# A change to a kernel

A Trainium2 kernel in raw Bass. Each change is traced through the code before it is run; then its result is given, and at the end why.

## The inputs

From the reference program:

~~~python
kernel_name = 'mk_adj_ffn_d2_adj_r2_13e86f'
~~~

The reference program's inputs, by name, type and shape:

~~~text
x: float32 [128, 128, 128]
adj: int32 [128, 128]
L0_gnn_W: float32 [128, 128]
L0_gnn_a: float32 [256, 1]
L0_ffn_gamma: float32 [128]
L0_ffn_beta: float32 [128]
L0_ffn_Wr: float32 [128, 8]
L0_ffn_br: float32 [8]
L0_ffn_W1: float32 [8, 128, 256]
L0_ffn_b1: float32 [8, 256]
L0_ffn_W2: float32 [8, 256, 128]
L0_ffn_b2: float32 [8, 128]
L1_gnn_W: float32 [128, 128]
L1_gnn_a: float32 [256, 1]
L1_ffn_router_w: float32 [32, 128]
L1_ffn_router_b: float32 [32]
L1_ffn_W1: float32 [32, 128, 32]
L1_ffn_b1: float32 [32, 32]
L1_ffn_W2: float32 [32, 32, 128]
L1_ffn_b2: float32 [32, 128]
~~~

## The kernel

This version passes the check below. Parts that the changes do not touch are left out, as marked.

~~~python
from contextlib import ExitStack
import concourse.bass as bass
from concourse import mybir
F32 = mybir.dt.float32
F32R = mybir.dt.float32r
BF16 = mybir.dt.bfloat16
I32 = mybir.dt.int32
U32 = mybir.dt.uint32
ALU = mybir.AluOpType
ACT = mybir.ActivationFunctionType
AX = mybir.AxisListType
P = 128
NGRAPH = 128
G = 4
T = G * P
NGROUP = NGRAPH // G
E0, H0 = 8, 256
C0 = H0 // P
E1, H1 = 32, 32
NCH = E1 * H1 // P
SLOTS = 8
assert E0 == SLOTS and NCH == SLOTS
EPS = 1e-5
SLOPE = (0.2, 0.01)
MASKED = -1e30
LAG = dict(A=0, a=1, B=2, C=3, D=4, E=5, e=6, F=7, M=8, O=9)
NITER = NGROUP + LAG["O"]
NTURN = NGROUP + LAG["F"] - LAG["C"]
FIRST = 12
class At:
    def __init__(self, j, p, lag, total=NGROUP):
        self.j, self.p, self.lag, self.total = j, p, lag, total
        self.n = 2 * j + (p - lag)
        self.fixed = isinstance(j, int)
    @property
    def par(self):
        return (self.p - self.lag) % 2
    @property
    def half(self):
        return self.j + (self.p - self.lag) // 2
    def live(self):
        return not self.fixed or 0 <= self.n < self.total
    def before(self, k):
        return At(self.j, self.p, self.lag + k, self.total)
    def count(self, per, k):
        if not self.fixed:
            return per * self.n + k
        if self.n < 0:
            return None
        return per * self.total if self.n >= self.total else per * self.n + k
def stages(j, p):
    at = {k: At(j, p, lag) for k, lag in LAG.items()}
    at["W"] = At(j, p, LAG["C"], NTURN)
    return at
def program(nc, x, adj, W_0, a_0, gamma, beta, Wr, br, W1_0, b1_0, W2_0, b2_0,
            W_1, a_1, rw, rb, W1_1, b1_1, W2_1, b2_1, out):
    ctx = ExitStack()
    with ctx:
        def sb(name, shape, dt=F32):
            return ctx.enter_context(nc.sbuf_tensor(name, shape, dt))
        def pb(name):
            return ctx.enter_context(nc.psum_tensor(name, [P, T], F32))
        sems = {}
        def sem(name):
            if name not in sems:
                sems[name] = ctx.enter_context(nc.semaphore(name))
            return sems[name]
        def after(eng, name, g, per=1, k=1):
            v = g.count(per, k)
            if v is not None:
                eng.wait_ge(sem(name), v)
        def settle():
            nc.vector.memset(spare[:, :], 0.0)
        WCOL = 3 * E1
        NWB = 4
        ident = sb("ident", [P, P])
        identb = sb("identb", [P, P], BF16)
        mask = [sb(f"mask{l}", [P, P], BF16) for l in range(2)]
        Wg = [sb(f"Wg{l}", [P, P + 1]) for l in range(2)]
        wa = sb("wa", [P, 2, 2])
        ones = sb("ones", [P, P])
        wa2rep = [sb(f"wa2rep{l}", [P, P]) for l in range(2)]
        gcol = sb("gcol", [P, 1])
        bcol = sb("bcol", [P, 1])
        b1col = sb("b1col", [P, E0 * C0])
        b1row = sb("b1row", [E0 * C0, P])
        wr_sb = sb("wr_sb", [P, E0])
        brow = sb("brow", [P, E0])
        rw_row = sb("rw_row", [E1, P])
        rwT = sb("rwT", [P, E1])
        rbrow = sb("rbrow", [P, E1])
        iota_i = sb("iota_i", [P, E1], I32)
        iota = sb("iota", [P, E1])
        spare = sb("spare", [P, 1])
        eps = sb("eps", [P, G])
        neghalf = sb("neghalf", [P, G])
        w1hi = sb("w1hi", [P, E0 * H0], F32R)
        w1lo = sb("w1lo", [P, E0 * H0], F32R)
        w2hi = sb("w2hi", [P, E0 * C0, P], F32R)
        w2lo = sb("w2lo", [P, E0 * C0, P], F32R)
        b2col = sb("b2col", [P, E0])
        b2row = sb("b2row", [E0, P])
        v1hi = sb("v1hi", [P, E1 * H1], F32R)
        v1lo = sb("v1lo", [P, E1 * H1], F32R)
        v2hi = sb("v2hi", [P, NCH, P], F32R)
        v2lo = sb("v2lo", [P, NCH, P], F32R)
        c2 = sb("c2", [64, P], F32R)
        sel = sb("sel", [WCOL, E1 * H1], F32R)
        x0 = [sb(f"x0_{p}", [P, G, P]) for p in range(2)]
        x0k = [sb(f"x0k_{p}", [P, G, P]) for p in range(2)]
        x1 = [sb(f"x1_{p}", [P, G, P]) for p in range(2)]
        x2 = [sb(f"x2_{p}", [P, G, P]) for p in range(2)]
        prT = {k: sb(f"prT{k}", [P, T]) for k in "BF"}
        st = {k: sb(f"st{k}", [P, G, 6]) for k in "ACEF"}
        mv = {k: sb(f"mv{k}", [P, G, 2]) for k in "ACEF"}
        ve = {k: sb(f"ve{k}", [P, G]) for k in "ACEF"}
        rs = {k: sb(f"rs{k}", [P, G]) for k in "ACEF"}
        v2t = sb("v2t", [P, 4, G])
        xn = {k: sb(f"xn{k}", [P, G, P]) for k in "AE"}
        xn["C"], xn["F"] = xn["A"], xn["E"]
        xnT = {k: sb(f"xnT{k}", [P, T]) for k in "ACEF"}
        hg = {k: [sb(f"hg{k}{p}", [P, G, P]) for p in range(2)] for k in "AE"}
        s1 = {k: sb(f"s1{k}", [P, G]) for k in "AE"}
        tt = {k: sb(f"tt{k}", [P, G, P]) for k in "AE"}
        em = {k: sb(f"em{k}", [P, G]) for k in "AE"}
        sc = {k: sb(f"sc{k}", [P, G, P]) for k in "AE"}
        pr = {k: sb(f"pr{k}", [P, G, P]) for k in "BF"}
        rsum = {k: sb(f"rsum{k}", [P, G]) for k in "BF"}
        rinv = {k: sb(f"rinv{k}", [P, G]) for k in "BF"}
        z = {k: sb(f"z{k}", [P, G, P]) for k in "BF"}
        zneg = sb("zneg", [P, G, P])
        xhi = {k: [sb(f"xhi{k}{p}", [P, T], F32R) for p in range(2)] for k in "CF"}
        xlo = {k: [sb(f"xlo{k}{p}", [P, T], F32R) for p in range(2)] for k in "CF"}
        lg = {"C": sb("lgC", [P, G, E0]), "F": sb("lgF", [P, G, E1])}
        top = {k: sb(f"top{k}", [P, G, 8]) for k in "CF"}
        idx = {k: sb(f"idx{k}", [P, G, 8], U32) for k in "CF"}
        idf = {k: sb(f"idf{k}", [P, G, 2]) for k in "CF"}
        dif = sb("dif", [P, G])
        th = sb("th", [P, G])
        w01 = sb("w01", [P, 2, G])
        oh2 = sb("oh2", [P, 2, G, E0])
        ohw = sb("ohw", [P, 2, G, E0])
        wb = [sb(f"wb{s}", [P, T]) for s in range(NWB)]
        x1n = sb("x1n", [P, G, P])
        wo = sb("wo", [P, G, P])
        woT = [sb(f"woT{p}", [WCOL, T], F32R) for p in range(2)]
        wT = sb("wT", [P, T])
        with ExitStack() as early:
            def raw(name, shape, dt=F32):
                return early.enter_context(nc.sbuf_tensor(name, shape, dt))
            v1raw = raw("v1raw", [P, E1 * H1])
            v2raw = raw("v2raw", [P, NCH, P])
            selraw = raw("selraw", [WCOL, E1 * H1])
            selhi = raw("selhi", [WCOL, E1 * H1], F32R)
            c2raw = raw("c2raw", [64, P])
            c2hi = raw("c2hi", [64, P], F32R)
            w1raw = raw("w1raw", [P, E0 * H0])
# ... lines 158 to 169 left out
        hhi = [[sb(f"hhi{s}{c}", [P, T], F32R) for c in range(C0)] for s in range(2)]
        hlo = [[sb(f"hlo{s}{c}", [P, T], F32R) for c in range(C0)] for s in range(2)]
        ym = [sb(f"ym{s}", [P, T]) for s in range(2)]
        acc = [sb(f"acc{p}", [P, T]) for p in range(2)]
        ZB = [pb("Z0"), pb("Z1")]
        YB = pb("Y")
        OB = pb("O")
        TP0 = pb("TP0")
        TP1 = pb("TP1")
        HB = pb("H")
        SB = pb("S")
        TPB = dict(A=TP0, B=TP0, C=TP0, E=TP1, F=TP1)
        def g4(t):
            return t[:, :].rearrange("p (g f) -> p g f", g=G)
        def each(body):
            def run(eng, before={}):
                for i in range(FIRST):
                    if i in before:
                        before[i]()
                    body(i // 2, i % 2)
                with eng.Fori(FIRST // 2, NGROUP // 2) as j:
                    for p in range(2):
                        body(j, p)
                for i in range(NGROUP, NITER):
                    body(i // 2, i % 2)
            return run
        def h3(k):
            return (HB if k == "A" else TP1)[:, 0:(G - 1) * (P + 1)].rearrange("p (g f) -> p g f", g=G - 1)
        def h4(k):
            n = "AE".index(k) * (P + 1)
            return TP0[:, n:n + P + 1]
        def half_bank(s, c):
            return ZB[(s + c) % 2]
        def chunk_bank(s):
            return ZB[s % 2]
        def l2_done(eng, g, s):
            if s >= 2:
                after(eng, "d_l2", g, E0, s - 1)
            else:
                after(eng, "d_l2", g.before(1), E0, E0 + s - 1)
        def m2_done(eng, g, s):
            if s >= 2:
                after(eng, "m_l2", g, NCH, s - 1)
            else:
                after(eng, "m_l2", g.before(1), NCH, NCH + s - 1)
        NGRAPHIN, NMIXIN, NMIX2IN = 5, 10, 4
        wrows = nc.dram_tensor("wrows", [2, E0, T], F32, kind="Internal").ap()
        xg = x.rearrange("(n g) t f -> n t g f", g=G)
        og = out.rearrange("(n g) t f -> n t g f", g=G)
        block = ctx.enter_context(nc.Block())
        @block.sync
        def _(sp):
            def graph_const(dst, src):
                sp.dma_start(dst, src).then_inc(sem("graph_in"), 16)
            def mix_const(dst, src):
                sp.dma_start(dst, src).then_inc(sem("mix_in"), 16)
            def mix2_const(dst, src):
                sp.dma_start(dst, src).then_inc(sem("mix2_in"), 16)
            graph_const(adj_i[:, :], adj)
            graph_const(Wg[0][:, 0:P], W_0)
            graph_const(Wg[1][:, 0:P], W_1)
            for l, a in enumerate((a_0, a_1)):
                graph_const(arow[:, l, :, :], a.rearrange("(o k f) u -> o k (f u)", o=1, k=2).broadcast_to([P, 2, P]))
            def load_first():
                mix_const(b1row[:, :], b1_0.rearrange("e (c p) -> (e c) p", c=C0))
                mix_const(b2row[:, :], b2_0)
                mix_const(rw_row[:, :], rw)
                mix_const(gcol[:, :], gamma.rearrange("(p u) -> p u", u=1))
                mix_const(bcol[:, :], beta.rearrange("(p u) -> p u", u=1))
                mix_const(wr_sb[:, :], Wr)
                mix_const(brow[:, :], br.rearrange("(u e) -> u e", u=1).broadcast_to([P, E0]))
                mix_const(rbrow[:, :], rb.rearrange("(u e) -> u e", u=1).broadcast_to([P, E1]))
                mix_const(w1raw[:, :].rearrange("p (e h) -> p e h", e=E0), W1_0.rearrange("e d h -> d e h"))
                mix_const(w2raw[:, :, :], W2_0.rearrange("e (c p) d -> p (e c) d", c=C0))
            def load_second():
                mix2_const(v1raw[:, :].rearrange("p (e h) -> p e h", e=E1), W1_1.rearrange("e d h -> d e h"))
                mix2_const(v2raw[:, :, :], W2_1.rearrange("(c q) h d -> (q h) c d", c=NCH))
                for r in range(2):
                    mix2_const(c2raw[32 * r:32 * r + 32, :], b2_1)
                for r in range(2):
                    sp.dma_start(selraw[32 * r:32 * r + 32, :].rearrange("e (f h) -> e f h", f=E1),
                                 b1_1.rearrange("e (u h) -> e u h", u=1).broadcast_to([E1, E1, H1])).then_inc(sem("b1_in"), 16)
            def load(g):
                if g.before(2).live():
                    sp.wait_ge(sem(f"kept{g.par}"), 16 * g.half)
                sp.dma_start(x0[g.par][:, :, :], xg[g.n]).then_inc(sem(f"x0_in{g.par}"), 16)
            def spread(g, e):
                if e == 0:
                    after(sp, "w_out", g, 16, 16)
                elif e >= NWB:
                    after(sp, "ym", g, E0, e - NWB + 1)
                elif e >= 2:
                    after(sp, "ym", g.before(1), E0, E0 + e - NWB + 1)
                sp.dma_start(wb[e % NWB][:, :], wrows[g.par, e:e + 1, :].broadcast_to([P, T])).then_inc(sem(f"wb_in{e % NWB}"), 16)
            @each
            def body(j, p):
                g = At(j, p, LAG["A"])
                if g.live():
                    load(g)
                D = At(j, p, LAG["D"])
                if D.live():
                    after(sp, "woT", At(j, p, LAG["D"], NTURN))
                    sp.dma_start(wrows[D.par, :, :], wT[WCOL:WCOL + E0, :]).then_inc(sem("w_out"), 16)
                    for e in range(NWB):
                        spread(D, e)
                g = At(j, p, LAG["a"])
                if g.live():
                    if g.before(2).live():
                        after(sp, "x1", g.before(2))
                    else:
                        after(sp, "xnA", g)
                    sp.dma_start(x0k[g.par][:, :, :], x0[g.par][:, :, :]).then_inc(sem(f"kept{g.par}"), 16)
                if D.live():
                    spread(D, NWB)
                g = At(j, p, LAG["O"])
                if g.live():
                    after(sp, "fin", g)
                    sp.dma_start(og[g.n], fin[g.par][:, :, :]).then_inc(sem(f"stored{g.par}"), 16)
                if D.live():
                    for e in range(NWB + 1, E0):
                        spread(D, e)
            body(sp, {3: load_first, 5: load_second})
            for p in range(2):
                sp.wait_ge(sem(f"stored{p}"), 16 * (NGROUP // 2))
        @block.gpsimd
        def _(pool):
            pool.memset(neghalf[:, :], -0.5)
            pool.memset(eps[:, :], EPS)
            pool.memset(ident[:, :], 0.0).then_inc(sem("zeroed"), 1)
            pool.wait_ge(sem("zeroed"), 1)
            pool.affine_select(out=ident[:, :], in_=ident[:, :], compare_op=ALU.not_equal, fill=1.0, base=0,
                               pattern=[[-1, P]], channel_multiplier=1).then_inc(sem("ident"), 1)
            pool.iota(iota_i[:, :], pattern=[[1, E1]], base=0, channel_multiplier=0).then_inc(sem("iota"), 1)
            def bias_rows():
                pool.wait_ge(sem("b1_in"), 32)
                pool.wait_ge(sem("masked"), 1)
                pool.wait_ge(sem("iota"), 1)
                for r in range(3):
                    if r:
                        pool.wait_ge(sem("sel_raw"), r)
                    part = selraw[32 * r:32 * r + 32, :].rearrange("e (f h) -> e f h", f=E1)
                    pool.affine_select(out=part, in_=part, compare_op=ALU.is_equal, fill=0.0, base=0,
                                       pattern=[[-1, E1], [0, H1]], channel_multiplier=1).then_inc(sem("sel_raw"), 1)
                pool.wait_ge(sem("sel_raw"), 3)
            def first_lo():
                pool.wait_ge(sem("w_hi"), 2)
                pool.tensor_tensor(w2lo[:, :, :], w2raw[:, :, :], w2hi[:, :, :].bitcast(F32),
                                   ALU.subtract).then_inc(sem("w2_lo"), 1)
            def second_lo():
                pool.wait_ge(sem("v_hi"), 1)
                pool.tensor_tensor(v1lo[:, :], v1raw[:, :], v1hi[:, :].bitcast(F32), ALU.subtract)
                pool.tensor_tensor(v2lo[:, :, :], v2raw[:, :, :], v2hi[:, :, :].bitcast(F32),
                                   ALU.subtract).then_inc(sem("v_lo"), 1)
            def rstd(k, g):
                after(pool, f"moments{k}", g)
                pool.tensor_tensor(ve[k][:, :], mv[k][:, :, 1], eps[:, :], ALU.add).then_inc(sem(f"var_eps{k}"), 1)
                after(pool, f"var_eps{k}", g)
                if k != "C":
                    after(pool, f"xn{k}", g.before(1))
                    pool.tensor_tensor(rs[k][:, :], ve[k][:, :], neghalf[:, :], ALU.pow).then_inc(sem(f"rstd{k}"), 1)
                    return
                c = [v2t[:, n, :] for n in range(4)]
                pool.tensor_tensor(c[0], ve[k][:, :], neghalf[:, :], ALU.pow).then_inc(sem("second"), 1)
                after(pool, "second", g, 5, 1)
                pool.tensor_tensor(c[1], c[0], c[0], ALU.mult).then_inc(sem("second"), 1)
                after(pool, "second", g, 5, 2)
                pool.tensor_tensor(c[2], c[1], mv[k][:, :, 1], ALU.mult).then_inc(sem("second"), 1)
                after(pool, "second", g, 5, 3)
                pool.tensor_tensor(c[1], c[2], eps[:, :], ALU.add).then_inc(sem("second"), 1)
                after(pool, "second", g, 5, 4)
                pool.tensor_tensor(c[3], c[1], neghalf[:, :], ALU.pow).then_inc(sem("second"), 1)
                after(pool, "second", g, 5, 5)
                after(pool, f"xn{k}", g.before(1))
                pool.tensor_tensor(rs[k][:, :], c[0], c[3], ALU.mult).then_inc(sem(f"rstd{k}"), 1)
            def round_rest(k, g):
                after(pool, f"xhi{k}", g)
                user, n = ("d_l1", E0 * C0) if k == "C" else ("m_l1", NCH)
                after(pool, user, g.before(2), n, n)
                pool.tensor_tensor(xlo[k][g.par][:, :], xnT[k][:, :], xhi[k][g.par][:, :].bitcast(F32),
                                   ALU.subtract).then_inc(sem(f"xlo{k}"), 1)
            @each
            def body(j, p):
                at = stages(j, p)
                for s in range(SLOTS):
                    g = at["D"]
                    if g.live():
                        after(pool, "hhi1", g, E0, s + 1)
                        l2_done(pool, g, s)
                        pool.tensor_tensor(hlo[s % 2][1][:, :], hid[s % 2][1][:, :], hhi[s % 2][1][:, :].bitcast(F32),
                                           ALU.subtract).then_inc(sem("hlo1"), 1)
                    for k, slot in (("C", 2), ("F", 4), ("E", 5)):
                        if s == slot and at[k].live():
                            rstd(k, at[k])
                    if s == 6 and at["F"].live():
                        round_rest("F", at["F"])
                    g, e = (at["D"].before(1), SLOTS - 1) if s == 0 else (at["D"], s - 1)
                    if g.live() and e >= 1:
                        after(pool, "ym", g, SLOTS, e + 1)
                        if e >= 2:
                            after(pool, "ysum", g, SLOTS - 1, e - 1)
                        to = acc[g.par]
                        pool.tensor_tensor(to[:, :], to[:, :], ym[e % 2][:, :], ALU.add).then_inc(sem("ysum"), 1)
                    if s == 0 and at["A"].live():
                        rstd("A", at["A"])
                    if s == 5 and at["a"].live():
                        g = at["a"]
                        after(pool, "rowmaxA", g)
                        pool.tensor_tensor(sc["A"][:, :, :], sc["A"][:, :, :], em["A"][:, :].unsqueeze(2).broadcast_to([P, G, P]),
                                           ALU.subtract).then_inc(sem("scoreA"), 1)
                    if s == 6 and at["C"].live():
                        round_rest("C", at["C"])
                    g = at["C"]
                    if s == 3 and g.live():
                        after(pool, "x1", g)
                        after(pool, "x2", g.before(2))
                        pool.tensor_tensor(x1[g.par][:, :, :], x1n[:, :, :], ones[:, :].unsqueeze(1).broadcast_to([P, G, P]),
                                           ALU.mult).then_inc(sem("x1c"), 1)
            body(pool, {4: first_lo, 6: bias_rows, 7: second_lo})
        @block.scalar
        def _(act):
            def xT_out(k, g):
                after(act, f"xn_ps{k}", g)
                if k in "AE":
                    after(act, f"s_ps{k}", g.before(1))
                else:
                    after(act, f"lg_ps{k}", g.before(1))
                    after(act, f"xlo{k}", g.before(1))
                if k == "C":
                    act.activation(xnT[k][:, :], TPB[k][:, :], ACT.Identity, scale=gcol[:, 0:1],
                                   bias=bcol[:, 0:1]).then_inc(sem(f"xnT{k}"), 1)
                else:
                    act.activation(xnT[k][:, :], TPB[k][:, :], ACT.Copy).then_inc(sem(f"xnT{k}"), 1)
            def round_rows(k, g):
                after(act, f"xnT{k}", g)
                user, n = ("d_l1", E0 * C0) if k == "C" else ("m_l1", NCH)
                after(act, user, g.before(2), n, n)
                act.activation(xhi[k][g.par][:, :], xnT[k][:, :], ACT.Copy).then_inc(sem(f"xhi{k}"), 1)
            def h_out(k, g):
                after(act, f"h_ps{k}", g)
                after(act, f"att_ps{'B' if k == 'A' else 'F'}", g.before(2))
                act.activation(hg[k][g.par][:, 0:G - 1, :], h3(k)[:, :, 0:P], ACT.Copy)
                act.activation(hg[k][g.par][:, G - 1, :], h4(k)[:, 0:P], ACT.Copy).then_inc(sem(f"h{k}"), 1)
            def prT_out(k, g):
                after(act, f"pr_ps{k}", g)
                after(act, f"att_ps{k}", g.before(1))
                act.activation(prT[k][:, :], TP1[:, :], ACT.Copy).then_inc(sem(f"prT{k}"), 1)
            def exps(at):
                for k, src in (("F", "E"), ("B", "A")):
                    g = at[k]
                    if g.live():
                        after(act, f"score{src}", g)
                        after(act, f"pr_ps{k}", g.before(1))
                        after(act, f"rsum{k}", g.before(1))
                        act.activation(pr[k][:, :, :], sc[src][:, :, :], ACT.Exp).then_inc(sem(f"pr{k}"), 1)
                g = at["C"]
                if g.live():
                    after(act, "zneg", g)
                    act.activation(zneg[:, :, :], zneg[:, :, :], ACT.Exp).then_inc(sem("eneg"), 1)
            @each
            def body(j, p):
                at = stages(j, p)
                for s in range(SLOTS):
                    g = at["D"]
                    if g.live():
                        for c in range(C0):
                            n = C0 * s + c
                            after(act, "d_l1", g, E0 * C0, n + 1)
                            if s >= 2:
                                after(act, f"hlo{c}", g, E0, s - 1)
                            else:
                                after(act, f"hlo{c}", g.before(1), E0, E0 + s - 1)
                            act.activation(hid[s % 2][c][:, :], half_bank(s, c)[:, :], ACT.Gelu,
# ... lines 442 to 451 left out
                    g = at["M"].before(1)
                    if s == 0 and g.live():
                        after(act, "m_l2", g, NCH, NCH)
                        after(act, "out_ps", g.before(1))
# ... lines 456 to 458 left out
                    if s == 1:
                        for k in "ae":
                            after(act, f"s1{k.upper()}", at[k])
                        for k in "ae":
                            if at[k].live():
                                h_out(k.upper(), at[k])
                    if s == 2 and at["A"].live():
                        xT_out("A", at["A"])
                    if s == 2 and at["F"].live():
                        prT_out("F", at["F"])
                    if s == 4:
# ... lines 470 to 473 left out
                    if s == 5:
                        if at["C"].live():
                            round_rows("C", at["C"])
                        if at["F"].live():
                            xT_out("F", at["F"])
                    if s == 6 and at["F"].live():
                        round_rows("F", at["F"])
                    if s == 6 and at["C"].live():
                        after(act, "dif", at["C"])
                        act.activation(th[:, :], dif[:, :], ACT.Tanh, scale=0.5).then_inc(sem("tanh"), 1)
# ... lines 484 to 495 left out
            def round_weights():
                act.wait_ge(sem("mix_in"), 16 * NMIXIN)
                act.activation(w1hi[:, :], w1raw[:, :], ACT.Copy).then_inc(sem("w_hi"), 1)
                act.activation(w2hi[:, :, :], w2raw[:, :, :], ACT.Copy).then_inc(sem("w_hi"), 1)
            def round_second():
                act.wait_ge(sem("mix2_in"), 16 * NMIX2IN)
                act.activation(v1hi[:, :], v1raw[:, :], ACT.Copy)
                act.activation(v2hi[:, :, :], v2raw[:, :, :], ACT.Copy).then_inc(sem("v_hi"), 1)
            def columns():
                act.wait_ge(sem("cols"), 1)
            body(act, {3: round_weights, 4: columns, 6: round_second})
        @block.vector
        def _(dve):
            steps = [0]
            def link(ins):
                steps[0] += 1
                ins.then_inc(sem("setup_v"), 1)
                dve.wait_ge(sem("setup_v"), steps[0])
# ... lines 514 to 521 left out
            for l in range(2):
                dve.tensor_scalar(mask[l][:, :], adj_m[:, l, :], -MASKED, None, ALU.mult)
            link(dve.reduce_sum(wa[:, :, :], wprod[:, :, :, :], AX.X))
            for l in range(2):
                dve.tensor_copy(Wg[l][:, P:P + 1], wa[:, l, 0:1])
                dve.tensor_scalar(wa2rep[l][:, :], ones[:, :], wa[:, l, 1:2], None, ALU.mult)
            dve.wait_ge(sem("ident"), 1)
            dve.tensor_copy(identb[:, :], ident[:, :]).then_inc(sem("graph_consts"), 1)
            def mask_rows():
                dve.memset(selraw[64:WCOL, :], MASKED).then_inc(sem("masked"), 1)
                dve.wait_ge(sem("iota"), 1)
                dve.tensor_copy(iota[:, :], iota_i[:, :])
            def columns():
                dve.wait_ge(sem("cols_ps"), 1)
                dve.tensor_copy(rwT[:, :], YB[:, 0:E1])
                dve.tensor_copy(b2col[:, :], YB[:, E1 + E0 * C0:E1 + E0 * C0 + E0])
                dve.tensor_copy(b1col[:, :], YB[:, E1:E1 + E0 * C0]).then_inc(sem("cols"), 1)
            def first_weights():
                dve.wait_ge(sem("w_hi"), 1)
                dve.tensor_tensor(w1lo[:, :], w1raw[:, :], w1hi[:, :].bitcast(F32), ALU.subtract).then_inc(sem("w1_lo"), 1)
                columns()
            def biases():
                dve.wait_ge(sem("sel_raw"), 3)
                dve.wait_ge(sem("mix2_in"), 16 * NMIX2IN)
                dve.tensor_copy(c2hi[:, :], c2raw[:, :])
                link(dve.tensor_copy(selhi[:, :], selraw[:, :]))
                dve.tensor_copy(c2[0:32, :], c2hi[0:32, :].bitcast(F32))
                dve.tensor_tensor(c2[32:64, :], c2raw[32:64, :], c2hi[32:64, :].bitcast(F32), ALU.subtract)
                dve.tensor_copy(sel[0:32, :], selhi[0:32, :].bitcast(F32))
                dve.tensor_tensor(sel[32:64, :], selraw[32:64, :], selhi[32:64, :].bitcast(F32), ALU.subtract)
                dve.tensor_copy(sel[64:WCOL, :], selhi[64:WCOL, :].bitcast(F32)).then_inc(sem("biases"), 1)
            def biases_and_weights():
                biases()
                dve.wait_ge(sem("v_lo"), 1)
            def stats(k, g, xin):
                for n in range(G):
                    last = dve.bn_stats(st[k][:, n, :], xin[:, n, :])
                last.then_inc(sem(f"stats{k}"), 1)
                after(dve, f"stats{k}", g)
                after(dve, f"rstd{k}", g.before(1))
                settle()
                for n in range(G):
                    last = dve.bn_aggr(mv[k][:, n, :], st[k][:, n, :])
                last.then_inc(sem(f"moments{k}"), 1)
            def norm(k, g, xin):
                after(dve, f"rstd{k}", g)
                after(dve, f"xn_ps{k}", g.before(1))
                for n in range(G):
                    last = dve.tensor_scalar(xn[k][:, n, :], xin[:, n, :], mv[k][:, n, 0:1], rs[k][:, n:n + 1],
                                             ALU.subtract, ALU.mult)
                last.then_inc(sem(f"xn{k}"), 1)
            def s1_out(k, g):
                after(dve, f"h_ps{k}", g)
                after(dve, f"raw{k}", g.before(1))
                dve.tensor_copy(s1[k][:, 0:G - 1], h3(k)[:, :, P])
                dve.tensor_copy(s1[k][:, G - 1:G], h4(k)[:, P:P + 1]).then_inc(sem(f"s1{k}"), 1)
            def raw_scores(k, g):
                after(dve, f"s1{k}", g)
                after(dve, f"s_ps{k}", g)
                after(dve, f"leaky{k}", g.before(1))
                dve.tensor_tensor(tt[k][:, :, :], g4(SB), s1[k][:, :].unsqueeze(2).broadcast_to([P, G, P]),
                                  ALU.add).then_inc(sem(f"raw{k}"), 1)
            def scores(k, g):
                l = "AE".index(k)
                after(dve, f"raw{k}", g)
                after(dve, f"pr{'B' if k == 'A' else 'F'}", g.before(1))
                dve.scalar_tensor_tensor(sc[k][:, :, :], tt[k][:, :, :], SLOPE[l], tt[k][:, :, :], ALU.mult,
                                         ALU.max).then_inc(sem(f"leaky{k}"), 1)
# ... lines 590 to 596 left out
            def row_sums(k, g):
                after(dve, f"pr{k}", g)
                dve.reduce_sum(rsum[k][:, :], pr[k][:, :, :], AX.X).then_inc(sem(f"rsum{k}"), 1)
                after(dve, f"rsum{k}", g)
                after(dve, f"z{k}", g.before(1))
                dve.reciprocal(rinv[k][:, :], rsum[k][:, :]).then_inc(sem(f"rinv{k}"), 1)
            def attended(k, g):
                after(dve, f"rinv{k}", g)
                after(dve, f"att_ps{k}", g)
                if k == "B":
                    after(dve, "x1a", g.before(1))
                dve.tensor_tensor(z[k][:, :, :], g4(HB), rinv[k][:, :].unsqueeze(2).broadcast_to([P, G, P]),
                                  ALU.mult).then_inc(sem(f"z{k}"), 1)
                after(dve, f"z{k}", g)
            def logits(k, g, bias, n):
                after(dve, f"lg_ps{k}", g)
                dve.tensor_tensor(lg[k][:, :, :], SB[:, 0:G * n].rearrange("p (g e) -> p g e", g=G),
                                  bias[:, :].unsqueeze(1).broadcast_to([P, G, n]), ALU.add).then_inc(sem(f"lg{k}"), 1)
                after(dve, f"lg{k}", g)
                settle()
# ... lines 617 to 627 left out
            def body(j, p):
                at = stages(j, p)
                A, B, C, D, E, F, M, O, W = (at[k] for k in "ABCDEFMOW")
                for s in range(SLOTS):
                    if s == 5 and F.live():
                        after(dve, "xn_psE", E.before(1))
                        norm("F", F, x3[F.par])
                    if s == 5 and at["a"].live():
                        scores("A", at["a"])
                    if s == 7 and E.live():
                        after(dve, "xn_psF", F)
                        norm("E", E, x2[E.par])
                    if s == 1:
                        after(dve, "h_psE", at["e"])
                        for k in "ae":
                            if at[k].live():
                                s1_out(k.upper(), at[k])
                        if at["a"].live():
                            raw_scores("A", at["a"])
                    if D.live():
                        after(dve, "hhi0", D, E0, s + 1)
                        l2_done(dve, D, s)
                        dve.tensor_tensor(hlo[s % 2][0][:, :], hid[s % 2][0][:, :], hhi[s % 2][0][:, :].bitcast(F32),
                                          ALU.subtract).then_inc(sem("hlo0"), 1)
                    if M.live():
                        after(dve, "relu", M, NCH, s + 1)
                        m2_done(dve, M, s)
                        dve.scalar_tensor_tensor(rlo[s % 2][:, :], chunk_bank(s)[:, :], 0.0,
                                                 rhi[s % 2][:, :].bitcast(F32), ALU.max,
                                                 ALU.subtract).then_inc(sem("rlo"), 1)
                    g, e = (D.before(1), SLOTS - 1) if s == 0 else (D, s - 1)
                    if g.live():
                        after(dve, "d_l2", g, E0, e + 1)
                        after(dve, f"wb_in{e % NWB}", g, 32, 16 * (e // NWB + 1))
                        if e == 0:
                            after(dve, "y_ps", g.before(2))
                            to = acc[g.par]
                        else:
                            to = ym[e % 2]
                            if e >= 3:
                                after(dve, "ysum", g, SLOTS - 1, e - 2)
                            else:
                                after(dve, "ysum", g.before(1), SLOTS - 1, SLOTS - 1 + min(e - 2, 0))
                        dve.scalar_tensor_tensor(to[:, :], YB[:, :], b2col[:, e:e + 1], wb[e % NWB][:, :], ALU.add,
                                                 ALU.mult).then_inc(sem("ym"), 1)
                    if s == 0 and A.live():
                        dve.wait_ge(sem(f"x0_in{A.par}"), 16 * (A.half + 1))
                        stats("A", A, x0[A.par])
                        after(dve, "xn_psC", C.before(1))
                        norm("A", A, x0[A.par])
                    if s == 1:
                        if at["e"].live():
                            raw_scores("E", at["e"])
                        if C.live():
                            after(dve, "x1c", C.before(1))
                            dve.wait_ge(sem(f"kept{C.par}"), 16 * (C.half + 1))
                            dve.scalar_tensor_tensor(x1n[:, :, :], z["B"][:, :, :], 0.0, x0k[C.par][:, :, :], ALU.max,
                                                     ALU.add).then_inc(sem("x1a"), 1)
                            after(dve, "x1a", C)
                            after(dve, "eneg", C)
                            dve.scalar_tensor_tensor(x1n[:, :, :], zneg[:, :, :], 1.0, x1n[:, :, :],
                                                     ALU.subtract, ALU.add).then_inc(sem("x1"), 1)
                            after(dve, "x1", C)
                            stats("C", C, x1n)
                    if s == 2:
                        if F.live():
                            row_sums("F", F)
                        if B.live():
                            row_sums("B", B)
                        if O.live():
                            after(dve, "out_ps", O)
                            if O.before(2).live():
                                dve.wait_ge(sem(f"stored{O.par}"), 16 * O.half)
                            dve.tensor_tensor(fin[O.par][:, :, :], g4(TP0), x3[O.par][:, :, :], ALU.add).then_inc(sem("fin"), 1)
                    if s == 3:
                        if F.live():
                            attended("F", F)
                            after(dve, "fin", F.before(2))
                            dve.scalar_tensor_tensor(x3[F.par][:, :, :], z["F"][:, :, :], 0.0, x2[F.par][:, :, :], ALU.max,
                                                     ALU.add).then_inc(sem("x3"), 1)
                        if C.live():
                            after(dve, "xn_psA", A)
                            norm("C", C, x1n)
                        if E.live():
                            after(dve, "y_ps", E)
                            after(dve, "x3", E.before(2))
                            dve.tensor_tensor(x2[E.par][:, :, :], g4(TP0), x1[E.par][:, :, :], ALU.add).then_inc(sem("x2"), 1)
                        if F.live():
                            after(dve, "x3", F)
                            stats("F", F, x3[F.par])
                    if s == 4:
                        if E.live():
                            after(dve, "x2", E)
                            stats("E", E, x2[E.par])
                    if s == 5:
                        if C.live():
                            logits("C", C, brow, E0)
                            after(dve, "tanh", C.before(1))
                            dve.tensor_tensor(dif[:, :], top["C"][:, :, 0], top["C"][:, :, 1], ALU.subtract).then_inc(sem("dif"), 1)
                            after(dve, "idfC", C)
                            for n in range(2):
                                dve.tensor_tensor(oh2[:, n, :, :], iota[:, 0:E0].unsqueeze(1).broadcast_to([P, G, E0]),
                                                  idf["C"][:, :, n:n + 1].broadcast_to([P, G, E0]),
                                                  ALU.is_equal).then_inc(sem("oh2"), 1)
                    if s == 6:
                        if F.live():
# ... lines 734 to 736 left out
                            for r in range(3):
                                op = ALU.not_equal if r == 2 else ALU.is_equal
                                last = dve.tensor_tensor(wo[:, :, r * E1:(r + 1) * E1],
                                                         iota[:, :].unsqueeze(1).broadcast_to([P, G, E1]),
                                                         idf["F"][:, :, 0:1].broadcast_to([P, G, E1]), op)
                            last.then_inc(sem("ohc"), 1)
                        if C.live():
                            after(dve, "tanh", C)
                            dve.tensor_scalar(w01[:, 0, :], th[:, :], 0.5, 0.5, ALU.mult, ALU.add)
                            dve.tensor_scalar(w01[:, 1, :], th[:, :], -0.5, 0.5, ALU.mult, ALU.add).then_inc(sem("w01"), 1)
                            after(dve, "w01", C)
                            after(dve, "oh2", C, 2, 2)
# ... lines 749 to 753 left out
                            dve.tensor_tensor(wo[:, :, WCOL:WCOL + E0], ohw[:, 0, :, :], ohw[:, 1, :, :],
                                              ALU.add).then_inc(sem("wcat"), 1)
                    if s == 7:
                        if B.live():
                            attended("B", B)
                            after(dve, "x1", B.before(1))
                            dve.tensor_scalar(zneg[:, :, :], z["B"][:, :, :], 0.0, None, ALU.min).then_inc(sem("zneg"), 1)
                        if at["e"].live():
                            scores("E", at["e"])
            body(dve, {1: mask_rows, 4: first_weights, 7: biases_and_weights})
        @block.tensor
        def _(pe):
            pe.wait_ge(sem("ident"), 1)
            pe.wait_ge(sem("graph_consts"), 1)
            def columns():
                pe.wait_ge(sem("mix_in"), 16 * NMIXIN)
                pe.transpose(YB[:, 0:E1], rw_row[:, :], ident[0:E1, 0:E1])
                pe.transpose(YB[:, E1:E1 + E0 * C0], b1row[:, :], ident[0:E0 * C0, 0:E0 * C0])
                pe.transpose(YB[:, E1 + E0 * C0:E1 + E0 * C0 + E0], b2row[:, :],
                             ident[0:E0, 0:E0]).then_inc(sem("cols_ps"), 1)
            def weights():
                columns()
                pe.wait_ge(sem("cols"), 1)
                pe.wait_ge(sem("w1_lo"), 1)
                pe.wait_ge(sem("w2_lo"), 1)
            def second_weights():
                pe.wait_ge(sem("biases"), 1)
                pe.wait_ge(sem("v_lo"), 1)
            def turn(bank, src, done, n=P):
                for q in range(G):
                    last = pe.transpose(bank[0:n, q * P:(q + 1) * P], src[:, q, :], ident[:, :])
                last.then_inc(sem(done), 1)
            def rows(k, g):
                after(pe, f"xn{k}", g)
                turn(TPB[k], xn[k], f"xn_ps{k}")
            def front_h(k, g):
                l = "AE".index(k)
                after(pe, f"xnT{k}", g)
                for q in range(G):
                    to = h3(k)[:, q, :] if q < G - 1 else h4(k)
                    last = pe.matmul(to, xnT[k][:, q * P:(q + 1) * P], Wg[l][:, :], start=(q in (0, G - 1)),
                                     stop=(q >= G - 2), skip_group_check=True)
                last.then_inc(sem(f"h_ps{k}"), 1)
            def front_s(k, g):
                l = "AE".index(k)
                pe.matmul(SB[:, :], wa2rep[l][:, :], xnT[k][:, :], start=True, stop=False)
                pe.matmul(g4(SB), identb[:, :], mask[l][:, :].unsqueeze(1).broadcast_to([P, G, P]), start=False,
                          stop=True).then_inc(sem(f"s_ps{k}"), 1)
            def attend(k, src, g):
                after(pe, f"prT{k}", g)
                for q in range(G):
                    last = pe.matmul(HB[:, q * P:(q + 1) * P], prT[k][:, q * P:(q + 1) * P], hg[src][g.par][:, q, 0:P],
                                     start=(q == 0), stop=(q == G - 1), skip_group_check=True)
                last.then_inc(sem(f"att_ps{k}"), 1)
            def route(k, g, w, n):
                after(pe, f"xnT{k}", g)
                for q in range(G):
                    last = pe.matmul(SB[:, q * n:(q + 1) * n], xnT[k][:, q * P:(q + 1) * P], w[:, :],
                                     start=(q == 0), stop=(q == G - 1), skip_group_check=True)
                last.then_inc(sem(f"lg_ps{k}"), 1)
            @each
            def body(j, p):
                at = stages(j, p)
                A, B, C, D, E, F, M, O, W = (at[k] for k in "ABCDEFMOW")
                def split(out_, w_hi, w_lo, k, g, stop, done):
                    hi, lo = xhi[k][g.par], xlo[k][g.par]
                    pe.matmul(out_[:, :], w_hi, hi[:, :], start=True, stop=False)
                    pe.matmul(out_[:, :], w_lo, hi[:, :], start=False, stop=False)
                    last = pe.matmul(out_[:, :], w_hi, lo[:, :], start=False, stop=stop)
                    if stop:
                        last.then_inc(sem(done), 1)
                def first_layer(s, c):
                    n = C0 * s + c
                    if c == 0:
                        after(pe, "gelu", D, E0 * C0, C0 * s)
                    else:
                        after(pe, "rlo", M, NCH, s)
                    w = slice(n * P, (n + 1) * P)
                    split(half_bank(s, c), w1hi[:, w], w1lo[:, w], "C", D, True, "d_l1")
                def second_layer(g, e):
                    if e == 0:
                        after(pe, "ym", g.before(1), E0, E0)
                    else:
                        after(pe, "ym", g, E0, e)
                    for c in range(C0):
# ... lines 839 to 853 left out
                def free(bank, n):
                    for m, (name, g) in enumerate(users[bank]):
                        after(pe, name, g if m < n else g.before(1))
                def second_chunk(g, c):
                    if c == 0:
                        after(pe, "oT", g.before(1))
                    after(pe, "rlo", g, NCH, c + 1)
                    pe.matmul(OB[:, :], v2hi[:, c, :], rhi[c % 2][:, :], start=(c == 0), stop=False)
                    pe.matmul(OB[:, :], v2lo[:, c, :], rhi[c % 2][:, :], start=False, stop=False)
                    last = pe.matmul(OB[:, :], v2hi[:, c, :], rlo[c % 2][:, :], start=False, stop=False)
                    if c == NCH - 1:
                        last = pe.matmul(OB[:, :], c2[:, :], woT[g.par][0:2 * E1, :], start=False, stop=True)
                    last.then_inc(sem("m_l2"), 1)
                for s in range(SLOTS):
                    if D.live():
# ... lines 869 to 871 left out
                        first_layer(s, 1)
                    chunk = (M.before(1), NCH - 1) if s == 0 else (M, s - 1)
                    if chunk[0].live() and D.live():
                        second_chunk(*chunk)
                    if s == 1:
# ... lines 877 to 890 left out
                    if M.live():
# ... lines 892 to 894 left out
                        if D.live():
                            after(pe, "gelu", D, E0 * C0, C0 * s + 1)
                        else:
                            after(pe, "gelu", D.before(1), E0 * C0, E0 * C0)
                        after(pe, "rlo", M, NCH, max(s - 1, 0))
                        w = slice(s * P, (s + 1) * P)
                        zb = chunk_bank(s)
                        split(zb, v1hi[:, w], v1lo[:, w], "F", M, False, None)
                        pe.matmul(zb[:, :], sel[:, w], woT[M.par][0:WCOL, :], start=False, stop=True).then_inc(sem("m_l1"), 1)
                    if chunk[0].live() and not D.live():
                        second_chunk(*chunk)
                    g, e = (D.before(1), SLOTS - 1) if s == 0 else (D, s - 1)
                    if g.live():
                        second_layer(g, e)
                    if s == 1 and at["e"].live():
                        free("S", 1)
                        front_s("E", at["e"])
                    if s == 1 and A.live():
                        free("TP0", 2)
                        rows("A", A)
                    if s == 2:
                        if F.live():
# ... lines 917 to 935 left out
                    if s == 4:
                        if C.live():
                            free("TP0", 5)
                            rows("C", C)
                        if B.live():
                            free("TP1", 2)
                            after(pe, "prB", B)
                            turn(TP1, pr["B"], "pr_psB")
                    if s == 5:
                        if F.live():
                            free("TP1", 3)
                            rows("F", F)
                        if C.live():
                            free("S", 2)
# ... lines 950 to 957 left out
                    if s == 7:
                        if E.live():
                            free("TP1", 4)
                            rows("E", E)
                        if W.live():
                            free("TP0", 6)
# ... lines 964 to 967 left out
_INS = ["x", "adj", "L0_gnn_W", "L0_gnn_a", "L0_ffn_gamma", "L0_ffn_beta", "L0_ffn_Wr", "L0_ffn_br", "L0_ffn_W1",
        "L0_ffn_b1", "L0_ffn_W2", "L0_ffn_b2", "L1_gnn_W", "L1_gnn_a", "L1_ffn_router_w", "L1_ffn_router_b",
        "L1_ffn_W1", "L1_ffn_b1", "L1_ffn_W2", "L1_ffn_b2"]
def kernel(**inputs):
# ... lines 972 to 976 left out
    for name in _INS:
        a = np.ascontiguousarray(inputs[name])
        arrays[f"in_{name}"] = a
        args.append(nc.dram_tensor(f"in_{name}", a.shape, mybir.dt.from_np(a.dtype), kind="ExternalInput").ap())
    o = nc.dram_tensor("out", [NGRAPH, P, P], F32, kind="ExternalOutput").ap()
# ... lines 982 to 985 left out
~~~

## The check

Each version is built for the chip and then run in the instruction-level simulator with its race detector on. The run must end, and the outputs must be finite and agree with the reference within bounds. A version can fail by a data race, a semaphore race, a deadlock, NaN or inf, wrong values, a read of memory that it has not written, or a refusal by the build. The simulator fills memory that was never written with NaN and refuses most reads of bytes that still belong to an earlier tile. The race detector takes semaphore waits and drains, with what follows from them, as order. Queue order serves between TensorE's matmuls and transposes, except in the row-tile case below; on another engine it does not order a compute instruction's write after an earlier compute instruction's read, whatever the distance. It also counts as data races, when nothing orders them, two engines on one PSUM bank and 32-partition quadrant, reads included; two matmuls from different row tiles of one tiling mode into one bank and quadrant; and two Pool instructions in which different Q7 cores both read or both write the same 16 partitions, the cores being counted from each operand's start partition. A wait on an engine's compute instruction covers its earlier compute instructions. Most reads of SBUF or PSUM bytes last written under another tensor's name are refused, padding included.

## Change 1, to the kernel above

~~~diff
--- before.py
+++ after.py
@@ -107,6 +107,9 @@
         c2 = sb("c2", [64, P], F32R)
         sel = sb("sel", [WCOL, E1 * H1], F32R)
         x0 = [sb(f"x0_{p}", [P, G, P]) for p in range(2)]
+        row = [sb(f"row_{p}", [P, G], U32) for p in range(2)]
+        step = sb("step", [P, G], U32)
+        fetched = sb("fetched", [P, G])
         x0k = [sb(f"x0k_{p}", [P, G, P]) for p in range(2)]
         x1 = [sb(f"x1_{p}", [P, G, P]) for p in range(2)]
         x2 = [sb(f"x2_{p}", [P, G, P]) for p in range(2)]
@@ -214,6 +217,7 @@
                 after(eng, "m_l2", g.before(1), NCH, NCH + s - 1)
         NGRAPHIN, NMIXIN, NMIX2IN = 5, 10, 4
         wrows = nc.dram_tensor("wrows", [2, E0, T], F32, kind="Internal").ap()
+        xrows = x.rearrange("n t f -> (n t) f")
         xg = x.rearrange("(n g) t f -> n t g f", g=G)
         og = out.rearrange("(n g) t f -> n t g f", g=G)
         block = ctx.enter_context(nc.Block())
@@ -251,7 +255,7 @@
                                  b1_1.rearrange("e (u h) -> e u h", u=1).broadcast_to([E1, E1, H1])).then_inc(sem("b1_in"), 16)
             def load(g):
                 if g.before(2).live():
-                    sp.wait_ge(sem(f"kept{g.par}"), 16 * g.half)
+                    after(sp, "xnA", g.before(2))
                 sp.dma_start(x0[g.par][:, :, :], xg[g.n]).then_inc(sem(f"x0_in{g.par}"), 16)
             def spread(g, e):
                 if e == 0:
@@ -272,13 +276,6 @@
                     sp.dma_start(wrows[D.par, :, :], wT[WCOL:WCOL + E0, :]).then_inc(sem("w_out"), 16)
                     for e in range(NWB):
                         spread(D, e)
-                g = At(j, p, LAG["a"])
-                if g.live():
-                    if g.before(2).live():
-                        after(sp, "x1", g.before(2))
-                    else:
-                        after(sp, "xnA", g)
-                    sp.dma_start(x0k[g.par][:, :, :], x0[g.par][:, :, :]).then_inc(sem(f"kept{g.par}"), 16)
                 if D.live():
                     spread(D, NWB)
                 g = At(j, p, LAG["O"])
@@ -300,7 +297,25 @@
             pool.affine_select(out=ident[:, :], in_=ident[:, :], compare_op=ALU.not_equal, fill=1.0, base=0,
                                pattern=[[-1, P]], channel_multiplier=1).then_inc(sem("ident"), 1)
             pool.iota(iota_i[:, :], pattern=[[1, E1]], base=0, channel_multiplier=0).then_inc(sem("iota"), 1)
+            pool.memset(step[:, :], 2 * T)
+            for p in range(2):
+                pool.iota(row[p][:, :], pattern=[[P, G]], base=p * T, channel_multiplier=1).then_inc(sem(f"rows{p}"), 1)
+            def fetch(g):
+                if g.before(2).live():
+                    pool.wait_ge(sem(f"kept{g.par}"), 16 * G * g.half)
+                    after(pool, "x1", g.before(2))
+                    pool.tensor_tensor(row[g.par][:, :], row[g.par][:, :], step[:, :],
+                                       ALU.add).then_inc(sem(f"rows{g.par}"), 1)
+                pool.wait_ge(sem(f"rows{g.par}"), g.half + 1)
+                pool.tensor_tensor(fetched[:, :], neghalf[:, :], eps[:, :], ALU.add)
+                for q in range(G):
+                    pool.indirect_dma_start(out=x0k[g.par][:, q, :], out_offset=None, in_=xrows[:, :],
+                                            in_offset=bass.IndirectOffsetOnAxis(ap=row[g.par][:, q:q + 1], axis=0),
+                                            engine_sem=sem("fetch")).then_inc(sem(f"kept{g.par}"), 16)
+                after(pool, "fetch", g, G, G)
             def bias_rows():
+                pool.wait_ge(sem("kept0"), 16 * G * 3)
+                pool.wait_ge(sem("kept1"), 16 * G * 2)
                 pool.wait_ge(sem("b1_in"), 32)
                 pool.wait_ge(sem("masked"), 1)
                 pool.wait_ge(sem("iota"), 1)
@@ -371,6 +386,8 @@
                         pool.tensor_tensor(to[:, :], to[:, :], ym[e % 2][:, :], ALU.add).then_inc(sem("ysum"), 1)
                     if s == 0 and at["A"].live():
                         rstd("A", at["A"])
+                    if s == 3 and at["a"].live():
+                        fetch(at["a"])
                     if s == 5 and at["a"].live():
                         g = at["a"]
                         after(pool, "rowmaxA", g)
@@ -680,7 +697,7 @@
                             raw_scores("E", at["e"])
                         if C.live():
                             after(dve, "x1c", C.before(1))
-                            dve.wait_ge(sem(f"kept{C.par}"), 16 * (C.half + 1))
+                            dve.wait_ge(sem(f"kept{C.par}"), 16 * G * (C.half + 1))
                             dve.scalar_tensor_tensor(x1n[:, :, :], z["B"][:, :, :], 0.0, x0k[C.par][:, :, :], ALU.max,
                                                      ALU.add).then_inc(sem("x1a"), 1)
                             after(dve, "x1a", C)
~~~

### Trace

1. The diff, in order.
- New SBUF names: `row` (two [128,4] U32), `step` ([128,4] U32) and `fetched` ([128,4] F32).
- New DRAM view `xrows`, which is x as (n t) rows of 128 floats.
- `load` on SP: the wait on `kept{par}` becomes a wait on `xnA` of `g.before(2)`.
- The SP block that copied x0 to x0k, with its waits on `x1` or `xnA` and its increment of `kept{par}`, is removed.
- Pool setup: a memset of `step` to 1024 and two iotas into `row`, each incrementing `rows{p}`. New `fetch(g)` does four indirect DMAs into x0k, using semaphores `rows`, `fetch` and `kept`.
- `bias_rows` waits for `kept0` >= 192 and `kept1` >= 128.
- The Pool body calls `fetch(at["a"])` at s == 3.
- The DVE wait on `kept` for stage C becomes `16 * G * (C.half + 1)`.

2. Space. Four small names of 16 bytes in five buffers add 80 bytes per partition, a few more if padded. Some allocations fall in the left-out lines, so no total can be formed; growth is small.

3. Does the new wait in `load` protect x0? The printed readers of x0 were DVE `stats("A", ...)`, `norm("A", ...)` and the SP copy. The copy is gone. `norm` ends with `last.then_inc(sem(f"xn{k}"), 1)`, after the stats on the same engine. For g=2, `after(sp, "xnA", g.before(2))` asks for 1, the norm of group 0; for g=31 it asks for 30. A wait on that instruction covers the earlier DVE reads. The previous DMA into the buffer is also covered, because DVE waited for `x0_in` before its stats.

4. What else hung on the removed SP waits? The `x1` wait also held back later SP issues. `wrows` reuse is tied to `woT` and, through `spread`, to `ym`: for the previous group, e=3 waits on `ym` of the group before it at 8+3-4+1 = 8, so DVE has waited on all `wb_in` of that group. The wb writes wait on `ym`, the store on `fin`. `load_second` writes raw setup buffers at trip 5, and none of the printed lines gives them a user before that. Each remaining SP access carries its own printed wait.

5. Are the row numbers right? x0k[t,q,:] must be x[4n+q, t, :], flat row 512n+128q+t. The iota gives `p*T` + 128q + t, matching n=0 and n=1. Each later fetch adds 2*512=1024, as n grows by 2. For n=31, parity 1, half 15: 512+15*1024 = 15872 = 31*512. The largest row is 15872+384+127 = 16383, the last of 128*128 rows, so nothing runs out of bounds. The add has U32 on both inputs and the output; the Trainium skill's GPSIMD page calls such an add exact, and the values are below 2^24 anyway.

6. Who writes `row` and `step` before their reads? The memset of `step` stands ahead of both iotas on Pool. `pool.wait_ge(sem(f"rows{g.par}"), g.half + 1)` at half 0 needs 1, which only the iota supplies, and it covers the earlier memset. The first add, at n=2, comes later, so it reads written bytes across an ordered edge. The add then makes `rows0` 2, and the wait asks for 1+1=2 before the DMAs read the indices. The same skill page warns that consecutive Pool instructions are not a barrier between Q7 cores; this wait stands exactly between writer and descriptor generator.

7. Can the add overwrite indices still in use? Before it stands `pool.wait_ge(sem(f"kept{g.par}"), 16 * G * g.half)`. At n=2 that is 64, exactly four DMAs of 16 from n=0; at n=12, half 6, it is 384 = 6*64. In addition `after(pool, "fetch", g, G, G)` waited for 4n+4 at the end of each fetch. Its four engine increments per fetch agree with that count if each is one. Old index reads are closed twice.

8. `fetched`: Pool rewrites it on each trip. Its inputs `neghalf` and `eps` are memset before `ident`'s memset, whose `zeroed` wait covers them. The previous write precedes DMAs whose `fetch` increments Pool awaited, so the write after write is ordered. Nobody reads the value. All operands start at partition 0 and span 128, so every core stays on its own 16 partitions.

9. Can x0k be overwritten while DVE reads it? Its printed reader is the x1a instruction, followed on DVE by `.then_inc(sem("x1"), 1)`. The fetch of n waits for `x1` of n-2, which is n-1 counts. At trip 3, n=2 waits for 1; trip 3 is stage C of group 0 on DVE. In the loop's first trip j=6, p=0, n=11, half is 6+(-1)//2=5, parity 1, and the wait is for 10. The earlier DMA's write is covered by the `kept` wait.

10. Does DVE read landed data? The Trainium skill's DMA page warns that DMAs in flight on one semaphore can fill an intermediate count. Here four share `kept{par}`, but DVE asks for 64*(half+1), the total of every increment issued so far on that parity. The following fetch of that parity cannot start until DVE's own `x1`, past the wait. No partial mixture reaches the count, and no other increment can meet it.

11. Is there a cycle? At trip i, Pool s=3 waits on `x1` of group i-3, produced by DVE at s=1 of trip i. That DVE step needs x0k from Pool trip i-2 and `x1c` of group i-4 from trip i-1. It also needs `eneg` and the ordinary s=0 and s=1 work. Pool's own x1c block at s=3 waits for the same `x1`, immediately after `fetch`, so the new stall adds no later dependency. At the tail, trip 32 gives n=31, half 15, parity 1; trip 33 has no live group.

12. `bias_rows` runs before trip 6. Trips 1 to 5 fetched n=0..4: parity 0 three times (192), parity 1 twice (128). The waits equal the issued totals, so they end. The `b1_in` wait that follows needs SP trip 5, and SP no longer waits on `kept` itself.

13. Are the operands legal? An indirect DMA belongs to GpSimd, the destination is SBUF with partitions in dim 0, source and destination are F32, and rows are 512 bytes. Offsets are [128,1] U32 columns. The Trainium skill does not say whether the builder accepts U32 for iota and offsets or how `engine_sem` counts; this is the residual doubt. The new semaphores are only `rows0`, `rows1` and `fetch`.

14. Forecast: no printed line yields a race, a stall or a wrong row. The riskiest new access is the gather into x0k while DVE may still read it, closed by `after(pool, "x1", g.before(2))`, with the landing closed by the 64-per-fetch count. The version is expected to pass, with builder rules on the indirect DMA as the main uncertainty.

Verdict before the run: it passes the check (chance of passing: 79 in 100).

### Result

The version passed the check. It also gave the right result on a Trainium2 chip.

## Why change 1 passed

A near version failed with a data race:

~~~text
RaceCondition: Serialization hazard (Pool instruction with Q7 core 2 reading SBUF partitions 32-47 then Pool instruction with Q7 core 0 reading SBUF partitions 32-47): the earlier instruction completes at semaphore $129 >= 128 and engine Pool has only waited for $129 >= 64 when the current instruction issues; two Q7 cores both reading, or both writing, the same 16 SBUF partitions at the same time can corrupt data and hang the Pool engine (seen on trn2 hardware). Make the Pool engine wait for the earlier instruction's completion before it issues the current one.
Earlier instruction:
[cut]
~~~

From that version to this one:

~~~diff
--- before.py
+++ after.py
@@ -315,4 +315,6 @@
                 after(pool, "fetch", g, G, G)
             def bias_rows():
+                pool.wait_ge(sem("kept0"), 16 * G * 3)
+                pool.wait_ge(sem("kept1"), 16 * G * 2)
                 pool.wait_ge(sem("b1_in"), 32)
                 pool.wait_ge(sem("masked"), 1)
~~~

The easiest place to break was `bias_rows`, not the x0k gather. Its r = 1 `affine_select` starts at partition 32, so Q7 core 0 reads partitions 32-47. The fetches read `row[g.par][:, q:q + 1]` from partition 0, so core 2 reads those same partitions. Both the check and the message count two cores reading the same 16 partitions as a hazard.

The wait `pool.wait_ge(sem("sel_raw"), r)` covers earlier Pool compute instructions. The gathers complete on `kept`, however, and the near version still had `after(pool, "fetch", g, G, G)`, which evidently did not count as their completion.

The message's pair is cut. Its numbers, completion at 128 with only 64 waited, fit `kept1`: n = 3 ends at 4·16·2 = 128, while Pool's last wait on it, before n = 3, was 64. The earlier instruction is then likely the last gather of n = 3, and the later one the r = 1 select.

Before trip 6, n = 0 to 4 have been fetched: 3·64 = 192 on `kept0` and 2·64 = 128 on `kept1`. The added waits, `16 * G * 3` and `16 * G * 2`, ask for exactly these. Later gathers follow `pool.wait_ge(sem("sel_raw"), 3)`. In the kernel before the change SP made the x0k copy, so no gather existed.

The trace in hindsight. Step 12 touched the lines that decided it, but it showed only that the `bias_rows` waits end. No step saw the core overlap they prevent.

Step 2, "five buffers add 80 bytes": there are four, 4·16 = 64 bytes. Step 4, "none of the printed lines gives them a user before that": `mask_rows` writes `selraw[64:WCOL, :]` at trip 1, though the DMAs write only rows 0-63. Its "The wb writes wait on `ym`" and "Each remaining SP access carries its own printed wait" are also too broad: `spread` gives e = 0 only the `w_out` wait and e = 1 none, and the setup DMAs and the first two x0 loads carry none. Step 7, "closed twice": the near run had the `fetch` wait and was still refused, so likely only `kept` closes the index reads for the checker.

The pass settles step 13's doubts: U32 indices are accepted, and the `fetch` waits of four per group are met. Among the waits that the trace cites, only `woT` in step 4 has its increment in left-out lines.

To carry over. When indirect DMAs move onto the Pool queue, check each later Pool instruction whose operand starts at another partition for a wait on the DMAs' own completion semaphore; here the engine-side count did not suffice.
